# A change to a kernel

A Trainium2 kernel in Tile. Each change is traced through the code before it is run; then its result is given, and at the end why.

## The kernel

This version passes the check below.

~~~python
import math
from contextlib import ExitStack
from itertools import chain
import concourse.bass as bass
import concourse.tile as tile
from concourse import mybir
from concourse.masks import make_identity
from concourse._compat import with_exitstack
F32 = mybir.dt.float32
AF = mybir.ActivationFunctionType
ALU = mybir.AluOpType
AX = mybir.AxisListType
PSUM = bass.MemoryType.PSUM
P = 128
EPS = 1e-5
CLIP_K = 54
LOWEST = -3.4e38
@with_exitstack
def decoder_layer(
    ctx: ExitStack,
    tc: tile.TileContext,
    x: bass.AP,
    xT: bass.AP,
    mem: bass.AP,
    memT: bass.AP,
    wqk: bass.AP,
    wqk_s: bass.AP,
    bqkv: bass.AP,
    wv: bass.AP,
    wv_s: bass.AP,
    wo: bass.AP,
    wo_s: bass.AP,
    bo: bass.AP,
    xwq: bass.AP,
    xwo: bass.AP,
    wgu: bass.AP,
    wdn: bass.AP,
    out: bass.AP,
):
    nc = tc.nc
    B, S, D = x.shape
    M = mem.shape[1]
    H = wqk.shape[0]
    KD = D // P
    NT = S // P
    NK = M // P
    NI = wgu.shape[0]
    BLK = 32
    NB = P // BLK
    GH = 4
    GW = GH * P
    NG = H // GH
    HK, HS, HD = KD // 2, S // 2, D // 2
    HSCALE = 1.0 / math.sqrt(P)
    const = ctx.enter_context(tc.tile_pool(name="const", bufs=1))
    small = ctx.enter_context(tc.tile_pool(name="small", bufs=6))
    sb = ctx.enter_context(tc.tile_pool(name="sb", bufs=1))
    ps = ctx.enter_context(tc.tile_pool(name="ps", bufs=2, space=PSUM))
    def bank(tag, name):
        return ps.tile([P, 512], F32, tag=tag, name=name)
    def double(name, shape=(2, 512)):
        return ps.tile([P, *shape], F32, tag="z", name=name)
    def place(tag, shape, name):
        return sb.tile([P, *shape], F32, tag=tag, name=name)
    ident = const.tile([P, P], F32, name="ident")
    make_identity(nc, ident)
    eps = const.tile([P, 1], F32, name="eps")
    nc.vector.memset(eps, EPS)
    bqkv_sb = const.tile([P, 3 * H + 4], F32, name="bqkv_sb")
    bq_sb, bk_sb, bv_sb = (bqkv_sb[:, n * H : (n + 1) * H] for n in range(3))
    cs = bqkv_sb[:, 3 * H :]
    coef = const.tile([P, 1], F32, name="coef")
    ALEFT = lambda a, c: {1: a[0], 2: a[1], 3: c[3], 4: a[3], 5: c[0], 6: c[1], 7: c[2]}
    BRIGHT = lambda b, c: {1: b[0], 2: b[2], 3: b[3], 4: c[3], 5: c[0], 6: c[1], 7: c[2]}
    def combine_a(eng, a, c):
        a00, a01, a10, a11 = a
        c = [c[:, n] for n in range(4)]
        eng.tensor_tensor(c[0], a10, a11, ALU.add)
        eng.tensor_tensor(c[1], c[0], a00, ALU.subtract)
        eng.tensor_tensor(c[2], a00, a10, ALU.subtract)
        eng.tensor_tensor(c[3], a01, c[1], ALU.subtract)
        return ALEFT(a, c)
    def combine_b(eng, b, c):
        b00, b01, b10, b11 = b
        c = [c[:, n] for n in range(4)]
        eng.tensor_tensor(c[0], b01, b00, ALU.subtract)
        eng.tensor_tensor(c[1], b11, c[0], ALU.subtract)
        eng.tensor_tensor(c[2], b11, b01, ALU.subtract)
        eng.tensor_tensor(c[3], b10, c[1], ALU.subtract)
        return BRIGHT(b, c)
    def blocks(w):
        k, n = w.shape[1] // 2, w.shape[2] // 2
        return w[:, :k, :n], w[:, :k, n:], w[:, k:, :n], w[:, k:, n:]
    def blocks_t(w):
        a00, a10, a01, a11 = blocks(w)
        return a00, a01, a10, a11
    def blocks_pair(w):
        k = w.shape[1] // 2
        return w[:, :k, 0, :], w[:, k:, 0, :], w[:, :k, 1, :], w[:, k:, 1, :]
    def sums_a(eng, a, c, steps):
        for n, w in enumerate(steps):
            a00, a01, a10, a11 = (f[:, w] for f in a)
            eng.tensor_tensor(c[0][n], a10, a11, ALU.add)
            eng.tensor_tensor(c[1][n], c[0][n], a00, ALU.subtract)
            yield
            eng.tensor_tensor(a10, a00, a10, ALU.subtract)
            eng.tensor_tensor(c[2][n], a01, c[1][n], ALU.subtract)
            yield
    def sums_b(eng, b, c):
        b00, b01, b10, b11 = b
        eng.tensor_tensor(c[0], b01, b00, ALU.subtract)
        eng.tensor_tensor(c[1], b11, c[0], ALU.subtract)
        eng.tensor_tensor(b01, b11, b01, ALU.subtract)
        eng.tensor_tensor(c[2], b10, c[1], ALU.subtract)
        return BRIGHT(b, (c[0], c[1], b01, c[2]))
    def chunks(f):
        return f if isinstance(f, list) else [f[:, k, :] for k in range(f.shape[1])]
    open_product = []
    seven_count = [0]
    def close():
        if open_product:
            open_product.pop()()
    def seven(name, stat, mov, cols, on_second, on_first, bias=(0.0, 0.0), late=False):
        n = seven_count[0] % 2
        seven_count[0] += 1
        r = bank("r", f"r{name}")[:, :HS]
        z = double(f"z{name}", (4, HS))
        u = place(f"u{n}", (3, HS), f"u{name}")
        def product(i, o, start=True):
            left, right = chunks(stat[i]), chunks(mov[i])
            for k in range(len(left)):
                nc.tensor.matmul(
                    o,
                    left[k][:, cols],
                    right[k],
                    start=start and k == 0,
                    stop=k == len(left) - 1,
                    skip_group_check=not start,
                )
        def keep(i, at):
            nc.scalar.activation(u[:, i, :], r, AF.Identity, bias=at)
        if late:
            product(2, z[:, 1, :])
        product(1, r)
        keep(0, bias[0])
        if not late:
            product(2, z[:, 1, :])
        product(5, z[:, 2, :])
        product(6, r, False)
        keep(1, bias[0])
        close()
        product(7, r, False)
        keep(2, bias[1])
        product(4, z[:, 0, :])
        on_second(z[:, 0::2, :], u[:, 2:3, :].to_broadcast([P, 2, HS]))
        def rest():
            product(3, z[:, 2, :], False)
            on_first(z[:, 1:3, :], u[:, 0:2, :])
        open_product.append(rest)
    res, rb, xts, xcs = {}, {}, {}, {}
    def load_xT(b):
        xt = place(f"xT{b}", (KD, S), f"x0T{b}")
        for n in range(2):
            nc.sync.dma_start(
                out=xt[:, n * HK : (n + 1) * HK, :],
                in_=xT[b, n * HD : (n + 1) * HD, :].rearrange("(k p) s -> p k s", p=P),
            )
        xts[b] = xt
    def combine_x(eng, b, name):
        xcs[b] = combine_b(eng, blocks(xts[b]), place(f"xc{b}", (4, HK, HS), f"{name}c{b}"))
    def load_residual():
        bo_sb = place("mt", (D,), "bo_sb")
        nc.sync.dma_start(out=bo_sb, in_=bo.to_broadcast([P, D]))
        for b in range(B):
            rb[b] = place(f"res{b}", (NT, D), f"res{b}")
            nc.sync.dma_start(out=rb[b], in_=x[b].rearrange("(t p) d -> p t d", p=P))
            for t in range(NT):
                res[b, t] = rb[b][:, t, :]
                nc.gpsimd.tensor_tensor(res[b, t], res[b, t], bo_sb, ALU.add)
    def load_const():
        nc.sync.dma_start(out=bqkv_sb, in_=bqkv)
    def coefficient():
        alpha = const.tile([P, 1], F32, name="alpha")
        nc.scalar.activation(alpha, cs[:, 2:3], AF.Exp, scale=-1.0)
        tau = const.tile([P, 1], F32, name="tau")
        nc.scalar.activation(tau, cs[:, 3:4], AF.Exp)
        beta = const.tile([P, 1], F32, name="beta")
        nc.vector.tensor_scalar_add(alpha, alpha, 1.0)
        nc.vector.reciprocal(alpha, alpha)
        nc.vector.tensor_mul(coef, alpha, cs[:, 0:1])
        nc.vector.tensor_scalar(beta, alpha, -1.0, 1.0, ALU.mult, ALU.add)
        nc.vector.tensor_mul(beta, beta, cs[:, 1:2])
        nc.vector.tensor_add(coef, coef, beta)
        nc.vector.tensor_scalar_mul(coef, coef, D**-0.5)
        nc.vector.tensor_mul(coef, coef, tau)
    def transpose_tokens(b, name):
        xt = place(f"xT{b}", (KD, S), f"{name}{b}")
        pts2 = [double(f"{name}ps{b}_{n}") for n in range(HK)]
        pt = [pts2[k // 2][:, k % 2, :] for k in range(KD)]
        for t in range(NT):
            for k in range(KD):
                nc.tensor.transpose(
                    pt[k][:, t * P : (t + 1) * P], res[b, t][:, k * P : (k + 1) * P], ident
                )
        for k in range(KD):
            if k % 2:
                nc.scalar.copy(xt[:, k, :], pt[k])
            else:
                nc.vector.tensor_copy(xt[:, k, :], pt[k])
        xts[b] = xt
    def turn(tiles, kc, tmps, dests, order=None):
        tg = NT // len(tmps)
        for g, tmp in zip(order or range(len(tmps)), tmps):
            for n in range(tg):
                nc.vector.transpose(
                    tmp[:, :, :, n, :].rearrange("p n k c -> p k n c"),
                    tiles[g * tg + n].rearrange("p (k n a) -> p k n a", n=NB, a=BLK),
                )
            for i in range(NB):
                for n in range(NB):
                    nc.sync.dma_start(
                        out=dests[i][n * BLK : (n + 1) * BLK, g, :, :],
                        in_=tmp[i * BLK : (i + 1) * BLK, n, :, :, :].rearrange("a k t c -> a k (t c)"),
                    )
            yield
    def turn_x(b, tmp, tag, name):
        xt = place(tag, (NB, KD, P), f"{name}{b}")
        for _ in turn(
            [res[b, t] for t in range(NT)],
            KD,
            [place(tmp, (NB, KD, NT, BLK), f"{name}t{b}")],
            [xt[:, i : i + 1, :, :] for i in range(NB)],
        ):
            pass
        xts[b] = xt
    def combine_turned(eng, b, tag, name):
        x4 = [
            xts[b][:, 2 * h : 2 * h + 2, k * HK : (k + 1) * HK, :].rearrange("p i k c -> p k i c")
            for k in range(2)
            for h in range(2)
        ]
        xcs[b] = combine_b(eng, x4, place(tag, (4, HK, 2, P), f"{name}c{b}"))
    def in_order(a):
        return a.rearrange("p (t i c) -> p i t c", t=NT, i=NB)
    def turned(a):
        return a.rearrange("p (i t c) -> p i t c", t=NT, i=NB)
    def layernorm(b, name):
        mv = small.tile([P, NT, 2], F32, tag="mv", name=f"mv{name}{b}")
        for t in range(NT):
            st = small.tile([P, 6], F32, tag="st", name=f"st{name}{b}_{t}")
            nc.vector.bn_stats(st, res[b, t])
            nc.vector.bn_aggr(mv[:, t, :], st)
        sd = small.tile([P, NT], F32, tag="sd", name=f"sd{name}{b}")
        nc.scalar.activation(sd, mv[:, :, 1], AF.Sqrt, bias=eps)
        nc.vector.reciprocal(sd, sd)
        nb = small.tile([P, NT], F32, tag="nb", name=f"nb{name}{b}")
        nc.vector.scalar_tensor_tensor(nb, mv[:, :, 0], -1.0, sd, ALU.mult, ALU.mult)
        for t in range(NT):
            r = res[b, t]
            nc.scalar.activation(
                r, r, AF.Identity, bias=nb[:, t : t + 1], scale=sd[:, t : t + 1]
            )
    half_m = M // 2
    mems, memTs, xw, qts, sts, ats = {}, {}, {}, {}, {}, {}
    def load_memT(b):
        if b == 0:
            mt = place("mt", (KD, M), "memT0")
            nc.sync.dma_start(out=mt, in_=memT[b].rearrange("(k p) m -> p k m", p=P))
            memTs[b] = [mt[:, :HK, :], mt[:, HK:, :]]
        else:
            memTs[b] = []
            for n in range(2):
                mt = place(f"tq{n}", (HK, M), f"memT1_{n}")
                nc.sync.dma_start(
                    out=mt,
                    in_=memT[b, n * HD : (n + 1) * HD, :].rearrange("(k p) m -> p k m", p=P),
                )
                memTs[b].append(mt)
    def load_mem(b):
        if b == 0:
            mt = place("mt", (NK, D), "mem0")
            nc.sync.dma_start(out=mt, in_=mem[b].rearrange("(k p) f -> p k f", p=P))
            mems[b] = [mt[:, : NK // 2, :], mt[:, NK // 2 :, :]]
        else:
            mems[b] = []
            for n in range(2):
                mt = place(f"pt{n}", (NK // 2, D), f"mem1_{n}")
                nc.sync.dma_start(
                    out=mt,
                    in_=mem[b, n * half_m : (n + 1) * half_m, :].rearrange("(k p) f -> p k f", p=P),
                )
                mems[b].append(mt)
    def load_xw(name, w, tag, b=0):
        xw[name] = place(tag, (KD, D), f"{name}{b}")
        nc.sync.dma_start(out=xw[name], in_=w.rearrange("(k p) f -> p k f", p=P))
    def xquery(b, is_turned=True):
        qt = place(f"xc{b}", (KD, S), f"qt{b}")
        for m in range(KD):
            pq = bank("r", f"xq{b}_{m}")
            for k in range(KD):
                nc.tensor.matmul(
                    pq,
                    xw["wq"][:, k, m * P : (m + 1) * P],
                    xts[b][:, :, k, :] if is_turned else xts[b][:, k, :],
                    start=(k == 0),
                    stop=(k == KD - 1),
                )
            if is_turned:
                nc.scalar.copy(in_order(qt[:, m, :]), turned(pq))
            else:
                nc.scalar.copy(qt[:, m, :], pq)
        qts[b] = qt
    def put(dst, z, u, is_turned=True):
        if not is_turned:
            nc.vector.tensor_add(dst.rearrange("p (h s) -> p h s", h=2), z, u)
            return
        o = in_order(dst)
        for h in range(2):
            nc.vector.tensor_add(
                o[:, 2 * h : 2 * h + 2],
                *(f[:, h, :].rearrange("p (i t c) -> p i t c", t=NT, i=NB // 2) for f in (z, u)),
            )
    def seven_xquery(b, w_tag, q_tag, c_tags):
        w = xw["wq"]
        for k in range(KD):
            nc.scalar.activation(w[:, k, :], w[:, k, :], AF.Copy, scale=coef)
        wc = combine_a(nc.gpsimd, blocks_t(w), place(w_tag, (4, HK, HD), f"wqc{b}"))
        qt = place(q_tag, (KD, S), f"qt{b}")
        q4 = blocks_t(qt)
        c12 = place(c_tags[0], (2, HK, HS), f"qc{b}_12")
        c4 = place(c_tags[1], (HK, HS), f"qc{b}_4")
        for m in range(HK):
            def second(z, u, m=m):
                put(qt[:, HK + m, :], z, u)
            def first(z, u, m=m):
                put(qt[:, m, :], z, u)
                c = [c12[:, 0, m : m + 1]], [c12[:, 1, m : m + 1]], [c4[:, m : m + 1]]
                for _ in sums_a(nc.vector, q4, c, [slice(m, m + 1)]):
                    pass
            seven(f"xq{b}_{m}", wc, xcs[b], slice(m * P, (m + 1) * P), second, first)
        close()
        qts[b] = ALEFT(q4, (c12[:, 0], c12[:, 1], q4[2], c4))
    def combine_memT(b, tags):
        mts = []
        t4 = place(tags[2], (2, HK, HS), f"mT{b}_4")
        for n in range(2):
            g = slice(n * S, (n + 1) * S)
            b4 = [f[:, :, g][:, :, h] for f in memTs[b] for h in (slice(0, HS), slice(HS, S))]
            t12 = place(tags[n], (2, HK, HS), f"mT{b}_{n}")
            mts.append(sums_b(nc.gpsimd, b4, (t12[:, 0], t12[:, 1], t4[:, n])))
        memTs[b] = mts
    def seven_xscores(b):
        for s in range(NT // 2):
            for n in range(2):
                def add(z, u, s=s, n=n, h=1):
                    o = sts[b, 2 * h + s][:, n * S : (n + 1) * S]
                    put(o, z, u, False)
                seven(
                    f"xs{b}_{s}_{n}",
                    qts[b],
                    memTs[b][n],
                    slice(s * P, (s + 1) * P),
                    add,
                    lambda z, u, add=add: add(z, u, h=0),
                    late=s == 0 and n == 0,
                )
        close()
    def score_tiles(b, tags):
        t = 0
        for tag, n in tags:
            sti = place(tag, (n, M), f"s{b}_{t}")
            for k in range(n):
                sts[b, t] = sti[:, k, :]
                t += 1
    def xscores(b, t):
        s = sts[b, t]
        sc = double(f"xs{b}_{t}", (M,))
        for half in range(2):
            cols = slice(half * half_m, (half + 1) * half_m)
            for k in range(KD):
                nc.tensor.matmul(
                    sc[:, cols],
                    qts[b][:, k, t * P : (t + 1) * P],
                    memTs[b][k // HK][:, k % HK, cols],
                    start=(k == 0),
                    stop=(k == KD - 1),
                )
            nc.scalar.activation(s[:, cols], sc[:, cols], AF.Copy, scale=coef)
    def clip(b, t, tag):
        s = sts[b, t]
        top = small.tile([P, 8], F32, tag="top", name=f"top{b}_{t}")
        nc.vector.max(top, s)
        mx = small.tile([P, 1], F32, tag="mx", name=f"mx{b}_{t}")
        nc.vector.tensor_scalar_mul(mx, top[:, 0:1], -1.0)
        work = place(tag, (M,), f"work{b}_{t}")
        src = s
        for r in range((CLIP_K - 1) // 8):
            nc.vector.match_replace(work, top, src, LOWEST)
            src = work
            top = small.tile([P, 8], F32, tag="top", name=f"top{b}_{t}_{r}")
            nc.vector.max(top, work)
            yield
        at = (CLIP_K - 1) % 8
        e = work
        nc.scalar.activation(e, s, AF.Exp, bias=mx)
        sm = small.tile([P, 1], F32, tag="xsm", name=f"xsm{b}_{t}")
        nc.vector.scalar_tensor_tensor(
            s, s, top[:, at : at + 1], e, ALU.is_ge, ALU.mult, accum_out=sm
        )
        nc.vector.reciprocal(sm, sm)
        nc.scalar.activation(s, s, AF.Copy, scale=sm)
        yield
    def clips(b, tags):
        for n, t in enumerate(range(NT) if b == 0 else (0, 2, 1, 3)):
            yield from clip(b, t, tags[n % len(tags)])
    def turn_weights(b, tmps, tags):
        tg = NT // len(tmps)
        at = [
            place(tag, (NB // 2 * len(tmps), NK, tg * BLK), f"at{b}_{n}")
            for n, tag in enumerate(tags)
        ]
        ats[b] = [
            a[:, :, k : k + NK // 2, :].rearrange("p i k c -> p k i c")
            for k in (0, NK // 2)
            for a in at
        ]
        dests = [at[i // 2][:, i % 2 * len(tmps) : (i % 2 + 1) * len(tmps), :, :] for i in range(NB)]
        shaped = (place(tag, (NB, NK, tg, BLK), f"att{b}_{n}") for n, tag in enumerate(tmps))
        yield from turn([sts[b, t] for t in range(NT)], NK, list(shaped), dests, (0, 2, 1, 3))
    def transpose_weights(b, tags):
        at = []
        for k in range(NK):
            if k % (NK // 2) == 0:
                ath = place(tags[k // (NK // 2)], (NK // 2, S), f"at{b}_{k}")
                at.append(ath)
            if k % 2 == 0:
                trs = double(f"atr{b}_{k}")
            tr = trs[:, k % 2, :]
            for t in range(NT):
                nc.tensor.transpose(
                    tr[:, t * P : (t + 1) * P], sts[b, t][:, k * P : (k + 1) * P], ident
                )
            nc.scalar.copy(ath[:, k % (NK // 2), :], tr)
        ats[b] = [a[:, :, h] for a in at for h in (slice(0, HS), slice(HS, S))]
    def combine_mem(b, tags):
        hk = NK // 2
        a4 = [f[:, :, h] for f in mems[b] for h in (slice(0, HD), slice(HD, D))]
        a4 = a4[0], a4[2], a4[1], a4[3]
        c1, c2 = (place(tags[n], (hk, HD), f"mc{b}_{n}") for n in range(2))
        c4 = [place(tag, (hk // 2, HD), f"mc{b}_{tag}") for tag in tags[2:]] if len(tags) > 3 else None
        if c4 is None:
            t = place(tags[2], (hk, HD), f"mc{b}_2")
            c4 = [t[:, : hk // 2], t[:, hk // 2 :]]
        steps = [slice(k, k + 2) for k in range(0, hk, 2)]
        mems[b] = ALEFT(a4, (c1, c2, a4[2], [c[:, k] for c in c4 for k in range(hk // 2)]))
        yield from sums_a(
            nc.gpsimd, a4, ([c1[:, w] for w in steps], [c2[:, w] for w in steps], c4), steps
        )
    def combine_at(b, tags):
        shape = (NK // 2, HS) if b == 0 else (NK // 2, NT * 2, BLK)
        c = [place(tag, shape, f"atc{b}_{n}") for n, tag in enumerate(tags)]
        ats[b] = sums_b(nc.vector, ats[b], c)
    def xattend(b, ot_tags):
        oth = [place(tag, (2, S), f"xo{b}_{n}") for n, tag in enumerate(ot_tags)]
        ot = [t[:, n, :] for t in oth for n in range(2)]
        for m in range(HK):
            seven(
                f"xav{b}_{m}",
                mems[b],
                ats[b],
                slice(m * P, (m + 1) * P),
                lambda z, u, m=m: put(ot[HK + m], z, u, b == 1),
                lambda z, u, m=m: put(ot[m], z, u, b == 1),
            )
            yield
        close()
        for t in range(NT):
            po = bank("r", f"xpo{b}_{t}")
            for k in (0, 2, 3, 1):
                nc.tensor.matmul(
                    po,
                    ot[k][:, t * P : (t + 1) * P],
                    xw["wo"][:, k, :],
                    start=(k == 0),
                    stop=(k == 1),
                )
            nc.vector.tensor_add(res[b, t], po, res[b, t])
    phases = [(0, 0), (0, 1)] + [(g, b) for b in range(B) for g in range(1, NG)]
    units = [(g, b, j) for g, b in phases for j in range(GH)]
    half_way = (NG + 1) * GH
    last = len(phases) - 1
    def owner(p):
        return 0 if p == 1 else p
    def place_of_qk(u):
        return (u if u < GH else (u - GH) % 5) if u < half_way else (1, 2, 0)[(u - half_way) % 3]
    qkw, vw, ow, ks, qs, pts, vs, ots, raw = {}, {}, {}, {}, {}, {}, {}, {}, {}
    parts = {}
    scale_count = [0]
    def load(key, tag, shape, source, scales):
        w = place(tag, shape, "w" + key)
        nc.sync.dma_start(out=w, in_=source)
        raw[key] = (w, scales)
    def load_scales(key, n, queue):
        w, scales = raw[key]
        at, sv = scales[n]
        part = w if at is None else w[:, at, :]
        sct = place(f"sc{scale_count[0] % 3}", tuple(part.shape[1:]), f"s{key}_{n}")
        scale_count[0] += 1
        queue.dma_start(out=sct, in_=sv)
        parts[key, n] = (part, sct)
    def dequantise(eng, key, n=0):
        part, sct = parts.pop((key, n))
        k = part.shape[1] // 2
        for w in (slice(0, k), slice(k, None)) if eng is nc.gpsimd else (slice(None),):
            eng.tensor_tensor(part[:, w], part[:, w], sct[:, w], ALU.mult)
    def load_qk(u):
        g, b, j = units[u]
        h = g * GH + j
        load(f"qk{u}", f"wqk{place_of_qk(u)}", (KD, 2, P), wqk[h], [(None, wqk_s[h])])
    def load_v(p):
        g, b = phases[p]
        load(
            f"v{p}",
            "wv",
            (KD, GW),
            wv[:, g * GW : (g + 1) * GW].rearrange("(k p) f -> p k f", p=P),
            [(slice(n * HK, (n + 1) * HK), wv_s[g, n]) for n in range(2)],
        )
    def load_o(p):
        g, b = phases[p]
        load(
            f"o{p}",
            "v0" if p == last else "wo",
            (GH, D),
            wo[g * GW : (g + 1) * GW, :].rearrange("(k p) f -> p k f", p=P),
            [(slice(n * 2, (n + 1) * 2), wo_s[g, n]) for n in range(2)],
        )
    def combine_qk(eng, u):
        w = raw[f"qk{owner(u // GH) * GH + u % GH}"][0]
        qkw[u] = combine_a(eng, blocks_pair(w), place(f"wc{u % 2}", (4, HK, P), f"wc{u}"))
    def combine_v(eng, p):
        w = raw[f"v{owner(p)}"][0]
        vw[p] = combine_a(eng, blocks_t(w), place("cmb0", (4, HK, GW // 2), f"vc{p}"))
    def values(p):
        g, b = phases[p]
        wc = vw.pop(p)
        vt = place(f"v{p % 2}", (NT, GW), f"v{p}")
        vr = vt.rearrange("p (h s) (c f) -> p h s c f", h=2, c=2)
        for s in range(NT // 2):
            def second(z, u, s=s):
                nc.vector.tensor_add(vr[:, :, s, 1, :], z, u)
            def first(z, u, s=s):
                nc.vector.tensor_add(vr[:, :, s, 0, :], z, u)
            seven(f"v{p}_{s}", xcs[b], wc, slice(s * P, (s + 1) * P), second, first)
        vs[p] = vt
    def queries_keys(u):
        g, b, j = units[u]
        h = g * GH + j
        qt = place(f"q{u % 2}", (2, HS), f"q{u}")
        kt = place(f"k{u % 2}", (2, HS), f"k{u}")
        seven(
            f"qk{u}",
            qkw[u],
            xcs[b],
            slice(0, P),
            lambda z, c: nc.vector.tensor_add(kt, z, c),
            lambda z, c: nc.vector.tensor_add(qt, z, c),
            (bq_sb[:, h : h + 1], bk_sb[:, h : h + 1]),
        )
        qs[u], ks[u] = qt.rearrange("p n s -> p (n s)"), kt.rearrange("p n s -> p (n s)")
    def weights(u):
        q, k = qs.pop(u), ks.pop(u)
        tq = place(f"tq{u % 2}", (NB, NT, NT, BLK), f"tq{u}")
        for t in range(NT):
            if t % 2 == 0:
                scs = double(f"sc{u}_{t}")
                nms = small.tile([P, 2], F32, tag="nm", name=f"nm{u}_{t}")
                for n in range(2):
                    nc.tensor.matmul(
                        scs[:, n, :],
                        q[:, (t + n) * P : (t + n + 1) * P],
                        k,
                        start=True,
                        stop=True,
                    )
                nc.vector.reduce_max(nms, scs, axis=AX.X, negate=True)
                nc.scalar.mul(nms, nms, HSCALE)
            pr = place(f"p{t}", (S,), f"p{u}_{t}")
            sm = small.tile([P, 1], F32, tag="sm", name=f"sm{u}_{t}")
            nc.scalar.activation(
                pr,
                scs[:, t % 2, :],
                AF.Exp,
                bias=nms[:, t % 2 : t % 2 + 1],
                scale=HSCALE,
                accum_out=sm,
            )
            nc.vector.reciprocal(sm, sm)
            nc.scalar.activation(pr, pr, AF.Copy, scale=sm)
            nc.vector.transpose(
                tq[:, :, :, t, :].rearrange("p n k c -> p k n c"),
                pr.rearrange("p (k n a) -> p k n a", n=NB, a=BLK),
            )
        pt = place(f"pt{u % 2}", (NB, NT, P), f"pt{u}")
        for n in range(NB):
            for i in range(NB):
                nc.sync.dma_start(
                    out=pt[n * BLK : (n + 1) * BLK, i, :, :],
                    in_=tq[i * BLK : (i + 1) * BLK, n, :, :, :].rearrange("a k t c -> a k (t c)"),
                )
        pts[u] = pt
    def attend(u):
        g, b, j = units[u]
        h = g * GH + j
        pt = pts.pop(u)
        av = bank("t", f"av{u}")
        for k in range(NT):
            nc.tensor.matmul(
                av,
                vs[u // GH][:, k, j * P : (j + 1) * P],
                pt[:, :, k, :],
                start=(k == 0),
                stop=(k == NT - 1),
            )
            if k == NT // 2 - 1:
                close()
        if j % 2 == 0:
            p = u // GH
            if p < last:
                ots[p, j // 2] = place(f"ot{j // 2}", (2, S), f"ot{u}")
            elif j == 0:
                pair = place("xc0", (2, 2, S), "ot_last")
                ots[p, 0], ots[p, 1] = pair[:, 0], pair[:, 1]
        nc.scalar.activation(
            in_order(ots[u // GH, j // 2][:, j % 2, :]),
            turned(av),
            AF.Identity,
            bias=bv_sb[:, h : h + 1],
        )
    def combine_o(eng, p):
        w = raw[f"o{p}"][0]
        ow[p] = combine_a(eng, blocks_t(w), place("wv" if p == last else "cmb1", (4, GH // 2, HD), f"oc{p}"))
    def project(p):
        g, b = phases[p]
        lo, hi = ots.pop((p, 0)), ots.pop((p, 1))
        oc = combine_b(
            nc.vector,
            (lo[:, :, :HS], lo[:, :, HS:], hi[:, :, :HS], hi[:, :, HS:]),
            place("cmb0", (4, GH // 2, HS), f"otc{p}"),
        )
        rr = rb[b].rearrange("p (h s) (c f) -> p h s c f", h=2, c=2)
        for s in range(NT // 2):
            def add(z, u, s=s, c=1):
                o = rr[:, :, s, c, :]
                if g == NG - 1:
                    nc.vector.tensor_add(o, o, u)
                nc.vector.tensor_add(o, z, o)
                if g < NG - 1:
                    nc.gpsimd.tensor_tensor(o, o, u, ALU.add)
            seven(
                f"o{p}_{s}",
                oc,
                ow[owner(p)],
                slice(s * P, (s + 1) * P),
                add,
                lambda z, u, add=add: add(z, u, c=0),
            )
        close()
    load_qk(0)
    load_scales("qk0", 0, nc.scalar)
    load_xT(0)
    load_const()
    load_qk(1)
    load_scales("qk1", 0, nc.sync)
    load_v(0)
    load_scales("v0", 0, nc.sync)
    dequantise(nc.vector, "qk0")
    combine_x(nc.vector, 0, "x0")
    combine_qk(nc.vector, 0)
    load_scales("v0", 1, nc.sync)
    coefficient()
    dequantise(nc.vector, "qk1")
    combine_qk(nc.gpsimd, 1)
    dequantise(nc.vector, "v0", 0)
    dequantise(nc.vector, "v0", 1)
    combine_v(nc.gpsimd, 0)
    queries_keys(0)
    queries_keys(1)
    weights(0)
    values(0)
    close()
    weights(1)
    load_qk(2)
    load_scales("qk2", 0, nc.sync)
    load_qk(3)
    load_scales("qk3", 0, nc.sync)
    load_xT(1)
    load_residual()
    dequantise(nc.gpsimd, "qk2")
    combine_qk(nc.gpsimd, 2)
    dequantise(nc.gpsimd, "qk3")
    load_o(0)
    load_scales("o0", 0, nc.sync)
    load_scales("o0", 1, nc.sync)
    dequantise(nc.gpsimd, "o0", 0)
    dequantise(nc.gpsimd, "o0", 1)
    combine_o(nc.gpsimd, 0)
    due = {}
    for p in range(2, len(phases)):
        for j in range(GH):
            due.setdefault(p * GH + j - 1, []).append((f"qk{p * GH + j}", 0))
        for n in range(2):
            due.setdefault(p * GH - 3 + n, []).append((f"v{p}", n))
            due.setdefault((p * GH + 3 if p < last else p * GH + 2) + n, []).append((f"o{p}", n))
    search0 = clips(0, ("work",))
    def step(n):
        for _ in range(n):
            next(search0, None)
    lag = 2
    for i in range(len(units)):
        g, b, j = units[i]
        u = i + lag
        if u < len(units):
            gu, bu, ju = units[u]
            if ju == 0:
                values(u // GH)
            queries_keys(u)
            for key, n in due.get(u, []):
                dequantise(nc.gpsimd, key, n)
                if key == f"qk{u + 1}":
                    combine_qk(nc.gpsimd, u + 1)
                    if ju == GH - 1:
                        combine_v(nc.gpsimd, (u + 1) // GH)
                if key[0] == "o" and n == 1:
                    combine_o(nc.gpsimd, int(key[1:]))
            if i == half_way + 1:
                transpose_tokens(0, "x1T")
                xquery(0, False)
            if u + 1 < 2 * GH:
                combine_qk(nc.gpsimd, u + 1)
                if u + 1 == GH:
                    combine_v(nc.gpsimd, 1)
        p = i // GH
        if j == 0 and 0 < p < last:
            project(p - 1)
            if p > 1:
                load_o(p)
        if i == len(units) - 2:
            project(last - 1)
            load_xw("wo", xwo, "wo")
        attend(i)
        if i > half_way + 1:
            step(1)
        if u < len(units):
            weights(u)
            if i == last * GH - 1:
                load_o(last)
            if 2 * GH <= u + 3 < len(units):
                load_qk(u + 3)
            if ju == 0 and 1 < u // GH + 1 < len(phases):
                load_v(u // GH + 1)
            for key, n in due.get(u + 1, []):
                load_scales(key, n, nc.sync)
        if i == 0:
            combine_x(nc.vector, 1, "x0")
        if i == 2 * GH:
            load_memT(0)
        if i == half_way:
            load_xw("wq", xwq, "cmb0")
            layernorm(0, "a")
        if i == half_way + 1:
            score_tiles(0, (("wqk3", 1), ("wqk4", 1), ("xT0", 2)))
        if half_way < i <= half_way + NT:
            xscores(0, i - half_way - 1)
        if i == half_way + NT + 1:
            load_mem(0)
        if i > half_way + 1:
            step(2)
        if i == len(units) - 2:
            for _ in search0:
                pass
            free_sc = [f"sc{(scale_count[0] + n) % 3}" for n in range(3)]
            for _ in combine_mem(0, ("wqk2", *free_sc[:2])):
                pass
            transpose_weights(0, ("xT1", "xc1"))
    load_memT(1)
    combine_at(0, (free_sc[2], "work", "ot0"))
    attended = xattend(0, ("wqk0", "wqk1"))
    next(attended)
    project(last)
    layernorm(1, "a")
    turn_x(1, "v0", "v1", "x1T")
    combine_turned(nc.vector, 1, "v0", "x1")
    load_xw("wq", xwq, "wv", 1)
    load_mem(1)
    for _ in attended:
        pass
    combine_memT(1, ("wqk3", "wqk4", "ot1"))
    NH = NI // 2
    NQ = NH // 2
    wdns = {}
    def load_wdn(b, half):
        t = place("mt", (NH, D), f"wdn{b}_{half}")
        rows = wdn[half * NH * P : (half + 1) * NH * P, :]
        nc.sync.dma_start(out=t, in_=rows.rearrange("(i p) f -> p i f", p=P))
        wdns[b, half] = t
    def combine_wdn(b, half):
        a00, a01, a10, a11 = blocks_t(wdns[b, half])
        c = []
        for n in range(2):
            tag = ("cmb", "tq")[b + half > 0]
            two = place(f"{tag}{n}", (2, NQ, HD), f"dc{b}_{half}_{n}")
            c += [two[:, 0], two[:, 1]]
        wdns[b, half] = ALEFT((a00, a01, a10, a11), c)
        for k in range(0, NQ, 2):
            w = slice(k, k + 2)
            nc.gpsimd.tensor_tensor(c[0][:, w], a10[:, w], a11[:, w], ALU.add)
            nc.gpsimd.tensor_tensor(c[1][:, w], c[0][:, w], a00[:, w], ALU.subtract)
            yield
            nc.gpsimd.tensor_tensor(c[2][:, w], a00[:, w], a10[:, w], ALU.subtract)
            nc.gpsimd.tensor_tensor(c[3][:, w], a01[:, w], c[1][:, w], ALU.subtract)
            yield
    def up(b, half, eng, search=iter(()), between=iter(())):
        hs, c = [], []
        for tag, n in (("wv", NQ), ("wqk3", NQ // 2), ("wqk4", NQ // 2)):
            t = place(tag, (n, S), f"h{b}_{half}_{len(hs)}")
            hs += [t[:, i, :] for i in range(n)]
        for tag in (("xT1", "xc1"), ("cmb0", "cmb1"))[b]:
            two = place(tag, (2, NQ, HS), f"hc{b}_{half}_{len(c)}")
            c += [two[:, 0], two[:, 1]]
        lo, hi = hs[:NQ], hs[NQ:]
        parts4 = [[h[:, cols] for h in hh] for hh in (lo, hi) for cols in (slice(0, HS), slice(HS, S))]
        b00, b01, b10, b11 = parts4
        sums = []
        def combine_h(n):
            k = n % NQ
            if n < NQ:
                eng.tensor_tensor(c[0][:, k], b01[k], b00[k], ALU.subtract)
            else:
                eng.tensor_tensor(c[1][:, k], b11[k], c[0][:, k], ALU.subtract)
                eng.tensor_tensor(c[2][:, k], b11[k], b01[k], ALU.subtract)
                eng.tensor_tensor(c[3][:, k], b10[k], c[1][:, k], ALU.subtract)
        for n in range(NH):
            i = half * NH + n
            wt = place(("sc0", "sc1", "wqk1", "wqk2")[n % (3 + b)], (KD, 2, P), f"wgu{i}_{b}")
            nc.sync.dma_start(out=wt, in_=wgu[i])
            wc = combine_a(
                nc.gpsimd,
                blocks_pair(wt),
                place(("wc0", "wc1", "wqk0")[n % 3], (4, HK, P), f"wc{i}_{b}"),
            )
            ut = place(f"k{n % 2}", (2, HS), f"ut{i}_{b}")
            def second(z, u, ut=ut):
                nc.vector.tensor_add(ut, z, u)
                if sums:
                    sums.pop()()
            def first(z, u, i=i, n=n, ut=ut, ht=hs[n]):
                gt = place(f"q{n % 2}", (2, HS), f"gt{i}_{b}")
                nc.vector.tensor_add(gt, z, u)
                sg = place(f"p{n % 2}", (2, HS), f"sg{i}_{b}")
                nc.scalar.activation(sg, gt, AF.Silu)
                nc.vector.tensor_mul(
                    in_order(ht),
                    turned(ut.rearrange("p n s -> p (n s)")),
                    turned(sg.rearrange("p n s -> p (n s)")),
                )
                sums.append(lambda: combine_h(n))
            seven(f"gu{i}_{b}", wc, xcs[b], slice(0, P), second, first)
            for _ in range(2):
                next(search, None)
            if n > 1:
                next(between, None)
        close()
        sums.pop()()
        return BRIGHT(parts4, c)
    def down(b, half, hc, last_one=False):
        rr = rb[b].rearrange("p (h s) (c f) -> p h s c f", h=2, c=2)
        for s in range(NT // 2):
            def add(z, u, s=s, c=1):
                o = rr[:, :, s, c, :]
                if last_one:
                    nc.vector.tensor_add(o, o, u)
                    nc.vector.tensor_add(o, z, o)
                else:
                    nc.vector.tensor_add(o, z, o)
                    nc.gpsimd.tensor_tensor(o, o, u, ALU.add)
            seven(
                f"pd{b}_{half}_{s}",
                hc,
                wdns[b, half],
                slice(s * P, (s + 1) * P),
                add,
                lambda z, u, add=add: add(z, u, c=0),
            )
    def finish(b):
        for t in (2, 0, 3, 1):
            r = res[b, t]
            st = small.tile([P, 6], F32, tag="st", name=f"stc{b}_{t}")
            nc.vector.bn_stats(st, r)
            mv = small.tile([P, 2], F32, tag="mvc", name=f"mvc{b}_{t}")
            nc.vector.bn_aggr(mv, st)
            sd = small.tile([P, 1], F32, tag="sdc", name=f"sdc{b}_{t}")
            nc.scalar.activation(sd, mv[:, 1:2], AF.Sqrt, bias=eps)
            nc.vector.reciprocal(sd, sd)
            nc.vector.tensor_scalar(r, r, mv[:, 0:1], sd, ALU.subtract, ALU.mult)
            nc.sync.dma_start(out=out[b, t * P : (t + 1) * P, :], in_=r)
    load_wdn(0, 0)
    layernorm(0, "b")
    turn_x(0, "xc0", "xT0", "x2T")
    combine_turned(nc.vector, 0, "xc0", "x2")
    seven_xquery(1, "xT1", "xc1", ("sc1", "p3"))
    score_tiles(1, (("v0", 2), ("v1", 2)))
    seven_xscores(1)
    for _ in combine_wdn(0, 0):
        pass
    search1 = clips(1, ("work",))
    hc = up(0, 0, nc.vector, search1, combine_mem(1, ("wqk2", "sc2", "p2", "p3")))
    down(0, 0, hc)
    load_wdn(0, 1)
    search1 = chain(search1, turn_weights(1, ("ot0", "ot1", "ot0", "ot1"), ("cmb0", "cmb1")))
    hc = up(0, 1, nc.vector, search1, combine_wdn(0, 1))
    for _ in search1:
        pass
    combine_at(1, ("v0", "v1", "work"))
    for _ in xattend(1, ("ot0", "ot1")):
        pass
    layernorm(1, "b")
    turn_x(1, "v0", "v1", "x2T")
    combine_turned(nc.vector, 1, "v0", "x2")
    down(0, 1, hc)
    close()
    finish(0)
    load_wdn(1, 0)
    hc = up(1, 0, nc.vector, between=combine_wdn(1, 0))
    down(1, 0, hc)
    load_wdn(1, 1)
    hc = up(1, 1, nc.vector, between=combine_wdn(1, 1))
    down(1, 1, hc, True)
    close()
    finish(1)
def kernel(**inputs):
    import numpy as np
    import concourse.bacc as bacc
    from concourse.bass_utils import run_bass_kernel_spmd
    a = {n: np.asarray(v) for n, v in inputs.items()}
    D = a["x"].shape[-1]
    wgu = a["L0_ffn_w_gate_up"]
    NI = wgu.shape[0] // (2 * P)
    lay = {
        "x": a["x"],
        "xT": a["x"].transpose(0, 2, 1),
        "mem": a["ctx_2048"],
        "memT": a["ctx_2048"].transpose(0, 2, 1),
    }
    def rows(n):
        return np.repeat(a[n], 32, axis=0)
    qk = np.stack([a[f"L0_attn_w{n}_codes"] for n in "qk"], 1)
    qk_s = np.stack([rows(f"L0_attn_w{n}_scales") for n in "qk"], 1)
    lay["wqk"] = qk.reshape(D // P, P, 2, -1, P).transpose(3, 1, 0, 2, 4)
    lay["wqk_s"] = qk_s.reshape(D // P, P, 2, -1, P).transpose(3, 1, 0, 2, 4)
    scalars = ("beta_q", "beta_k", "gate", "log_tau")
    lay["bqkv"] = np.concatenate(
        [a[f"L0_attn_b{n}"].reshape(-1, P).T for n in "qkv"]
        + [np.tile(a[f"L0_xattn_{n}"].reshape(1, 1), (P, 1)) for n in scalars],
        1,
    )
    lay["bo"] = a["L0_attn_bo"].reshape(1, -1)
    for n in "vo":
        lay[f"w{n}"] = a[f"L0_attn_w{n}_codes"]
    v_s = rows("L0_attn_wv_scales").reshape(2, D // P // 2, P, -1, 4 * P)
    lay["wv_s"] = v_s.transpose(3, 0, 2, 1, 4)
    o_s = rows("L0_attn_wo_scales").reshape(-1, 2, 2, P, D)
    lay["wo_s"] = o_s.transpose(0, 1, 3, 2, 4)
    lay["xwq"] = a["L0_xattn_W_qkv"][:D].T
    lay["xwo"] = a["L0_xattn_W_o"].T
    lay["wgu"] = wgu.reshape(2, NI, P, D // P, P).transpose(1, 4, 3, 0, 2)
    lay["wdn"] = a["L0_ffn_w_down"].T
    nc = bacc.Bacc(
        "TRN2", target_bir_lowering=False, num_devices=1, dynamic_dma_scratch_size=1024
    )
    arrays, args = {}, []
    names = ["x", "xT", "mem", "memT", "wqk", "wqk_s", "bqkv", "wv", "wv_s", "wo", "wo_s", "bo"]
    names += ["xwq", "xwo", "wgu", "wdn"]
    for n in names:
        v = lay[n]
        v = np.ascontiguousarray(v)
        arrays[f"in_{n}"] = v
        args.append(
            nc.dram_tensor(f"in_{n}", v.shape, mybir.dt.from_np(v.dtype), kind="ExternalInput").ap()
        )
    args.append(nc.dram_tensor("out_0", a["x"].shape, F32, kind="ExternalOutput").ap())
    with tile.TileContext(nc) as tc:
        decoder_layer(tc, *args)
    r = run_bass_kernel_spmd(nc, [arrays], core_ids=[0])
    return r.results[0]["out_0"]
~~~

## The check

Each version is built for the chip and then run in the instruction-level simulator with its race detector on. The run must end, and the outputs must be finite and agree with the reference within bounds. A version can fail by a data race, a semaphore race, a deadlock, NaN or inf, wrong values, a read of memory that it has not written, or a refusal by the build. The simulator fills memory that was never written with NaN and refuses most reads of bytes that still belong to an earlier tile. Tile gives a tile its slot at its first write; tiles of one tag take their slots in the order in which the code first writes them, while other ready work may be reordered; a deadlock over slots is found when the kernel is built.

## Change 1, to the kernel above

~~~diff
--- before.py
+++ after.py
@@ -413,7 +413,7 @@
     def clips(b, tags):
         for n, t in enumerate(range(NT) if b == 0 else (0, 2, 1, 3)):
             yield from clip(b, t, tags[n % len(tags)])
-    def turn_weights(b, tmps, tags):
+    def turn_weights(b, tmps, tags, c_tags):
         tg = NT // len(tmps)
         at = [
             place(tag, (NB // 2 * len(tmps), NK, tg * BLK), f"at{b}_{n}")
@@ -426,7 +426,18 @@
         ]
         dests = [at[i // 2][:, i % 2 * len(tmps) : (i % 2 + 1) * len(tmps), :, :] for i in range(NB)]
         shaped = (place(tag, (NB, NK, tg, BLK), f"att{b}_{n}") for n, tag in enumerate(tmps))
-        yield from turn([sts[b, t] for t in range(NT)], NK, list(shaped), dests, (0, 2, 1, 3))
+        order = (0, 2, 1, 3)
+        b4, c, before = ats[b], None, None
+        for t, _ in zip(order, turn([sts[b, t] for t in range(NT)], NK, list(shaped), dests, order)):
+            if before is None:
+                c = [place(tag, (NK // 2, NT * 2, BLK), f"atc{b}_{n}") for n, tag in enumerate(c_tags)]
+            else:
+                yield
+                sums_b(nc.vector, *([f[:, :, before::NT, :] for f in fs] for fs in (b4, c)))
+            before = t
+            yield
+        sums_b(nc.vector, *([f[:, :, before::NT, :] for f in fs] for fs in (b4, c)))
+        ats[b] = BRIGHT(b4, (c[0], c[1], b4[1], c[2]))
     def transpose_weights(b, tags):
         at = []
         for k in range(NK):
@@ -457,8 +468,7 @@
             nc.gpsimd, a4, ([c1[:, w] for w in steps], [c2[:, w] for w in steps], c4), steps
         )
     def combine_at(b, tags):
-        shape = (NK // 2, HS) if b == 0 else (NK // 2, NT * 2, BLK)
-        c = [place(tag, shape, f"atc{b}_{n}") for n, tag in enumerate(tags)]
+        c = [place(tag, (NK // 2, HS), f"atc{b}_{n}") for n, tag in enumerate(tags)]
         ats[b] = sums_b(nc.vector, ats[b], c)
     def xattend(b, ot_tags):
         oth = [place(tag, (2, S), f"xo{b}_{n}") for n, tag in enumerate(ot_tags)]
@@ -917,11 +927,10 @@
     hc = up(0, 0, nc.vector, search1, combine_mem(1, ("wqk2", "sc2", "p2", "p3")))
     down(0, 0, hc)
     load_wdn(0, 1)
-    search1 = chain(search1, turn_weights(1, ("ot0", "ot1", "ot0", "ot1"), ("cmb0", "cmb1")))
+    search1 = chain(search1, turn_weights(1, ("ot0", "ot1", "ot0", "ot1"), ("cmb0", "cmb1"), ("sc2", "work", "wqk2")))
     hc = up(0, 1, nc.vector, search1, combine_wdn(0, 1))
     for _ in search1:
         pass
-    combine_at(1, ("v0", "v1", "work"))
     for _ in xattend(1, ("ot0", "ot1")):
         pass
     layernorm(1, "b")
~~~

### Trace

1. The diff, hunk by hunk.
 - `turn_weights` gains `c_tags`.
 - Its body now steps `turn(...)` through `zip`. It places three tiles `atc{b}_{n}` of shape `(NK // 2, NT * 2, BLK)`, runs `sums_b` on slices `before::NT` of `ats[b]` and of those tiles, and sets `ats[b]` to a `BRIGHT` dictionary.
 - `combine_at` keeps only the b == 0 shape.
 - The call for b = 1 passes `("sc2", "work", "wqk2")`.
 - `combine_at(1, ("v0", "v1", "work"))` is removed. No PSUM bank or hand-written semaphore is touched.

2. Shapes. `xscores` writes `sc[:, cols]` of width `half_m`, and `seven_xscores` covers M with two pieces of S. With S = D = 512 this gives M = 1024, NK = 8, NT = 4, NB = 4, HK = 2 and HS = HD = 256. The four `tmps` make tg = 1, so each `at` tile is (2*4, 8, 32) = 2048 fp32, or 8 KiB. Each entry of `ats[1]` is a view [P, 4, 8, 32], and each `atc` tile is [P, 4, 8, 32] = 1024 fp32, or 4 KiB. The tags `sc2` and `wqk2` already carry 1024-element tiles, and `work` carries (M,) = 1024. No slot grows.

3. Does `before::NT` select the columns that turn g wrote? `dests[i]` is `at[i // 2][:, i % 2 * 4 : (i % 2 + 1) * 4]`, and `turn` writes index g inside it. Tile g therefore lands at i-indices g and g + 4 of each `at`. For before = 0 the slice gives 0 and 4; for 2 it gives 2 and 6; for 1, 1 and 5; for 3, 3 and 7. Operands are [P, 4, 2, 32] on both sides. They match, and the values are those of the old single pass.

4. Are all four turns summed, and each after its DMAs were traced?
 - Trip 1 (t = 0): turn 0, tiles `c` placed, yield.
 - Trip 2 (t = 2): turn 2, yield, sums for 0, yield.
 - Trip 3 (t = 1): turn 1, yield, sums for 2, yield.
 - Trip 4 (t = 3): turn 3, yield, sums for 1, yield.
 - After the loop: sums for 3.
 `zip` draws from `order` first, so a fifth `next` stops there, and `turn` has nothing left after its fourth yield. The argument generator is unpacked at once by `*`, so `before` holds the intended value.

5. Is the in-place write to `b01` safe? `sums_b` reads b01 for `c[0]`, then writes `b01 = b11 - b01`. The slices of different turns are disjoint, so a later turn's DMA does not touch a slice already summed. The final `BRIGHT(b4, (c[0], c[1], b4[1], c[2]))` equals what `sums_b` returns for the whole. The operands are fp32 SBUF tensors on VectorE spanning all 128 partitions, with the steps only in free dimensions. This closes.

6. When does the generator finish? `clip` yields 53 // 8 = 6 times plus once, which is 7 per tile and 28 for `clips(1, ...)`. `wv` holds NQ rows of 512 in 2048 elements, so NQ = 4 and NH = 8. `up(0, 0)` consumes 16 steps and `up(0, 1)` the remaining 12 by its sixth trip. The last two trips step `turn_weights` four times, and `for _ in search1` drains it before `xattend(1, ...)`. `ats[1]` is a dictionary by then.

7. Who holds `work`? The last holder is `work1_{t}` of the final clip, whose readers are traced before `turn_weights` starts through `chain`. Nothing after needs it. It passes to `atc1_1` with no cycle.

8. Who holds `sc2` and `wqk2`? The `between` argument of `up(0, 0, ...)` is `combine_mem(1, ("wqk2", "sc2", "p2", "p3"))`. Inside it, `c1, c2 = (place(tags[n], (hk, HD), ...) for n in range(2))` puts `mc1_0` on `wqk2` and `mc1_1` on `sc2`. `sums_a` yields four times and `between` is stepped for n = 2..7, so both tiles are fully written during `up(0, 0)`.

9. Are these two tiles dead when `atc1_0` and `atc1_2` are first written? `mems[b] = ALEFT(a4, (c1, c2, a4[2], ...))` maps 5 to c1 and 6 to c2. `xattend(1, ...)` passes `mems[b]` as the stationary operand of `seven`, where `product(5, z[:, 2, :])` reads `mc1_0` and `product(6, r, False)` reads `mc1_1`, for m = 0 and m = 1. These reads come after `turn_weights` in the code. The tiles are live.

10. What does the slot allocator make of it? Pool `sb` has `bufs=1`, so `sc2` and `wqk2` have one slot each. `atc1_0` takes the `sc2` slot at its first write, `tensor_tensor(c[0], b01, b00, ...)` for before = 0. That slot is freed only after every accessor of `mc1_1`, the last being `product(6)` of m = 1 in `xattend(1)`.

11. Can that product run first? In `xattend(1)` the moving operand is `ats[1]`, with 5 mapped to `c[0]` = `atc1_0` and 6 to `c[1]` = `atc1_1`. `atc1_1` is computed from `atc1_0` by `tensor_tensor(c[1], b11, c[0], ...)`, so `product(6)` needs data derived from `atc1_0`. The cycle is: first write of `atc1_0` → release of `mc1_1` → `product(6)` → `atc1_1` → write of `atc1_0`. No reordering breaks it, because every edge is a data or slot dependency.

12. Is there a second cycle through `wqk2`? `atc1_2` needs the slot of `mc1_0`, released after `product(5)` of m = 1, which needs `atc1_0`. That wait alone does not need `atc1_2`. However, `product(7)` of m = 0 reads `ats[1][7]` = `c[2]` = `atc1_2`, and it is issued on TensorE before `product(5)` of m = 1. The accumulated bank `r` and its reader `keep(2, ...)` depend on it too. This is a further blockage behind the first one.

13. Could a different user of the tags change this? `up` with b = 0 cycles `("sc0", "sc1", "wqk1", "wqk2")[n % 3]`, so it uses only the first three and never `sc2`. The removed call used `v0` and `v1`, which held scores dead by the end of the turns, so the passing kernel had no such wait.

14. Weighing. Slices, order and shapes of the new sums are right. The fault is in `c_tags`: `sc2` and `wqk2` still hold combined memory blocks that the consumer of the new tiles also reads. The cycle over `sc2` is certain on every schedule and is met while slots are assigned, before any value is computed. Wrong values or stale reads cannot come first, because the new tile never receives the slot while `mc1_1` has pending readers. The forecast is a deadlock over slots found at the build.

Verdict before the run: it deadlocks (chance of passing: 2 in 100).

### Result

The version deadlocked.

~~~text
DeadlockException: Deadlock detected!
Tile atc1_0_5608 (needed by I-5665, InstTensorTensor from kernel.py::111) is waiting for a slot of tag 'sc2' of pool 'sb' (bufs=1); all of that tag's slots are held by mc1_1_4960.
Tile wdn1_0_5988 (needed by I-5989, InstDMACopy from kernel.py::815) is waiting for a slot of tag 'mt' of pool 'sb' (bufs=1); all of that tag's slots are held by wdn0_1_5276.
Tile wgu6_1_6209 (needed by I-6210, InstDMACopy from kernel.py::856) is waiting for a slot of tag 'wqk1' of pool 'sb' (bufs=1); all of that tag's slots are held by wgu2_1_6057.
Tile wgu4_1_6133 (needed by I-6134, InstDMACopy from kernel.py::856) is waiting for a slot of tag 'sc0' of pool 'sb' (bufs=1); all of that tag's slots are held by wgu0_1_5995.
Tile wgu5_1_6170 (needed by I-6171, InstDMACopy from kernel.py::856) is waiting for a slot of tag 'sc1' of pool 'sb' (bufs=1); all of that tag's slots are held by wgu1_1_6022.
Tile zpd0_1_0_5877 (needed by I-5884, InstMatmult from kernel.py::132) is waiting for a slot of tag 'z' of pool 'ps' (bufs=2); all of that tag's slots are held by zxav1_0_5728, zxav1_1_5760.
If the tiles on a line above must be live at the same time, raise bufs= for their tag or give some of them another tag.
  line 1001, in kernel: with tile.TileContext(nc) as tc:
~~~

## Trying a fix

Steps 9 to 11 found it: the message's `atc1_0_5608` waits for `sc2`, held by `mc1_1_4960`. Step 9's `wqk2` overlap needs mending too. The three tiles need slots whose holders die without the sums; `work`, `v0` and `v1` have such holders.

~~~diff
--- before.py
+++ after.py
@@ -928,5 +928,5 @@
     down(0, 0, hc)
     load_wdn(0, 1)
-    search1 = chain(search1, turn_weights(1, ("ot0", "ot1", "ot0", "ot1"), ("cmb0", "cmb1"), ("sc2", "work", "wqk2")))
+    search1 = chain(search1, turn_weights(1, ("ot0", "ot1", "ot0", "ot1"), ("cmb0", "cmb1"), ("work", "v0", "v1")))
     hc = up(0, 1, nc.vector, search1, combine_wdn(0, 1))
     for _ in search1:
~~~

`c[0]` takes `work`, free after the last clip. `c[1]` waits for turn 1's transpose out of `v0`, `c[2]` for turn 3's out of `v1`. Turn 3's temporary on `ot1` needs only turn 2's DMAs, traced before any sum, so no cycle returns. No slot grows: `v0` and `v1` hold 2048 elements. The risk is that early sums wait on transposes traced later, which needs reordering. Chance of passing: 88 in 100.

The patched version passed the check.

The run confirms that the three tiles build on `work`, `v0` and `v1` and that the sliced sums give values within bounds; the patched version was not run on a chip. It cures the fault, but every slice's sum now waits at `c[2]` for turn 3's transpose out of `v1`, so part of the overlap goes. "`wqk2` overlap needs mending too" is not proven: no run tested that tag alone.

## Why change 1 failed

The rule is in the code and the message: on a tag with one slot (`bufs=1`), a tile cannot share the tag with a tile whose remaining reader needs the new one. Before the change `combine_at(1, ("v0", "v1", "work"))` protected these lines: it ran after all turns and took slots whose scores and work tile had had their last read.

On a chip. The build stops while the instructions are being ordered, so no program exists and nothing reaches a chip.

The trace in hindsight. Steps 8 to 11 decided it.

Step 12 is false in "`product(7)` of m = 0 reads `ats[1][7]` = `c[2]` = `atc1_2`" and in "`keep(2, ...)` depend on it too". `BRIGHT(b4, (c[0], c[1], b4[1], c[2]))` maps 7 to `b4[1]` and 4 to `atc1_2`, so `product(4, z[:, 0, :])` is the reader and `keep(2, ...)` does not use that tile.

Its "further blockage" is not shown by that route either. Only code order puts `product(4)` of m = 0 before `product(5)` of m = 1, and other ready work may be reordered. `product(5)` of m = 1 needs no data computed from `atc1_2`, so no second cycle of data and slot edges is established. The message lists no wait on `wqk2`, and the patched version uses neither `sc2` nor `wqk2` for these tiles.

Steps 2 and 6 rest on inferred sizes: S, D, M and NI are not printed. The deadlock does not depend on the exact step count. The patched version keeps the slices, the order and the final dictionary of the change, so its pass bears out steps 3 to 5 on the values.

To carry over. When a combine step moves earlier onto new tags of a `bufs=1` pool, find the current holder of each tag and its last reader. If that reader also consumes the new tile or something computed from it, the slots deadlock.
